# A change to a kernel

A Trainium2 kernel in Tile for eight cores. Each change is traced through the code before it is run; then its result is given, and at the end why.

## The inputs

From the reference program:

~~~python
kernel_name = 'mk_xattn_seq_d2_seqx_r8_6285d1'
~~~

The reference program's inputs, by name, type and shape, before any split over the cores:

~~~text
x: bfloat16 [4, 256, 512]
ctx_4096: bfloat16 [4, 1601, 512]
fside_BxSxS_0: bfloat16 [4, 256, 256]
~~~

## The kernel

This version passes the check below.

~~~python
from contextlib import ExitStack
from concourse import bass, mybir
from concourse.libnrt import get_dma_mask_from_physical, PhysicalAddress, logical_to_physical_core_id
from concourse.masks import make_identity
F32 = mybir.dt.float32
BF16 = mybir.dt.bfloat16
ACT = mybir.ActivationFunctionType
OP = mybir.AluOpType
POOL = mybir.EngineType.Pool
SP = mybir.EngineType.SP
ACTE = mybir.EngineType.Activation
BIG = -(2.0**100)
NODE = 128
def input_shard_spec():
    b = (("core_a", "core_b"), None, None)
    return {"x": b, "ctx_4096": b}
def _target(arm, rank):
    lg = arm.logical
    dst = lg - lg % 8 + rank
    phys = logical_to_physical_core_id(dst % NODE, arm.node_id_4 & 1, trn_type="TRN2")
    pa = PhysicalAddress.from_phys(phys)
    assert phys // 8 == arm.pa.phys // 8
    return pa, get_dma_mask_from_physical(arm.pa.phys, phys)
def _mask_from(arm, src, dst):
    lg = arm.logical - arm.logical % 8
    phys = [
        logical_to_physical_core_id((lg + r) % NODE, arm.node_id_4 & 1, trn_type="TRN2") for r in (src, dst)
    ]
    return get_dma_mask_from_physical(*phys)
def _arms(tc, *engines):
    for arm in tc.SwitchCoreId(list(engines), n=2 * NODE):
        yield arm, arm.logical % 8
def kernel(tc, ins, outs):
    nc = tc.nc
    x, ctx, w = ins["x"], ins["ctx_4096"], ins["fside_BxSxS_0"]
    out = outs[0]
    with (
        tc.sbuf_pool(name="const", bufs=1) as const,
        tc.sbuf_pool(name="work", bufs=2) as work,
        tc.psum_pool(name="ps", bufs=1) as ps,
        ExitStack() as stack,
    ):
        c_sb = const.tile([128, 12, 512], BF16, name="c_sb")
        c_tail = const.tile([128, 512], BF16, name="c_tail")
        x_sb = const.tile([128, 2, 256], BF16, name="x_sb")
        w_sb = const.tile([128, 4, 2, 256], BF16, name="w_sb")
        at_own = [const.tile([128, 4, 128], BF16, name=f"at_own{t}") for t in range(2)]
        zt = [[const.tile([128, 256], BF16, name=f"zt{b}_{t}") for t in range(2)] for b in range(8)]
        zp = [[const.tile([128, 256], BF16, name=f"zp{b}_{t}") for t in range(2)] for b in range(8)]
        s_own = const.tile([128, 2, 256], BF16, name="s_own")
        s_peer = const.tile([128, 2, 256], BF16, name="s_peer")
        mine = const.tile([128, 2, 256], BF16, name="mine")
        gat = [const.tile([128, 2, 256], BF16, name=f"gat{b}") for b in range(8)]
        cuts = [(0, 1), (1, 3), (3, 6), (6, 9), None, (9, 11), (11, 12)]
        main = ctx[0, 0:1536, :].rearrange("(p k) m -> p k m", k=12)
        for cut in cuts:
            if cut is None:
                nc.sync.dma_start(out=c_tail[0:65, :], in_=ctx[0, 1536:1601, :])
            else:
                nc.sync.dma_start(out=c_sb[:, cut[0] : cut[1], :], in_=main[:, cut[0] : cut[1], :])
        h_sp = nc.sync.partition_id() % 2
        xr = x[0].rearrange("(c p) n -> p c n", p=128)
        nc.sync.dma_start(out=x_sb[:], in_=xr[:, :, bass.ds(h_sp * 256, 256)])
        nc.sync.dma_start(out=w_sb[:], in_=w.rearrange("b (o p) i -> p b o i", p=128))
        h_pe = nc.tensor.partition_id() % 2
        h_act = nc.scalar.partition_id() % 2
        junk = const.tile([128, 512], BF16, name="junk")
        neg_half = const.tile([128, 128], BF16, name="neg_half")
        ident_f = const.tile([128, 128], F32, name="ident_f")
        ident = const.tile([128, 128], BF16, name="ident")
        big_i = const.tile([128, 128], BF16, name="big_i")
        nc.vector.memset(junk[:], 0.0)
        nc.vector.memset(neg_half[:], -0.5)
        make_identity(nc, ident_f[:])
        cc = stack.enter_context(
            tc.collective(
                replica_groups=[list(range(8))],
                shared_outs=[t[:] for z in zp for t in z] + [s_peer[:]] + [t[:] for t in gat],
                sems=25,
            )
        )
        z_sems, f_sems, s_sem = cc.sems[0:16], cc.sems[16:24], cc.sems[24]
        def send_pair(moves):
            for arm, rank in _arms(tc, POOL):
                pa, mask = _target(arm, rank ^ 1)
                for dst, src, sem in moves:
                    cc.remote_dma(
                        dst, src, remote_sem=sem, pid=pa.pnc, routing_id=pa.rid, dma_engine_mask=mask
                    )
            for dst, src, sem in moves:
                cc.wait_inc(sem, 16, acquire=[dst])
        banks = [f"bank{i}" for i in range(8)]
        def psum(i, shape, dt=F32):
            return ps.tile(shape, dt, name=f"ps{i}", tag=banks[i])
        stack.enter_context(
            tc.manual_schedule(
                engines={mybir.EngineType.PE, mybir.EngineType.DVE, mybir.EngineType.Activation}
            )
        )
        nc.vector.tensor_copy(ident[:], ident_f[:])
        nc.vector.tensor_scalar(out=big_i[:], in0=ident_f[:], scalar1=BIG, scalar2=None, op0=OP.mult)
        warm = psum(7, [128, 512])
        for _ in range(5):
            nc.tensor.matmul(warm[:], junk[:, 0:128], junk[:], start=True, stop=True)
        g = [psum(t, [128, 512]) for t in range(2)]
        sq = const.tile([128, 13, 256], F32, name="sq")
        nc.vector.memset(sq[:, 12, :], 0.0)
        def gram(k, first=False):
            c = c_sb[:, k, :] if k < 12 else c_tail[0:65, :]
            for t in range(2):
                nc.tensor.matmul(
                    g[t][:], c[:, bass.ds(h_pe * 256 + t * 128, 128)], c,
                    start=first, stop=False, skip_group_check=True,
                )
        def add(o, a, b):
            nc.vector.tensor_tensor(sq[:, o, :], sq[:, a, :], sq[:, b, :], op=OP.add)
        for cut in cuts:
            if cut is None:
                nc.scalar.square(sq[0:65, 12, :], c_tail[0:65, bass.ds(h_act * 256, 256)])
                gram(12)
            else:
                nc.scalar.square(sq[:, cut[0] : cut[1], :], c_sb[:, cut[0] : cut[1], bass.ds(h_act * 256, 256)])
                for k in range(*cut):
                    gram(k, first=(k == 0))
        add(0, 0, 1)
        add(0, 0, 2)
        add(0, 0, 3)
        add(0, 0, 4)
        add(0, 0, 5)
        add(6, 6, 7)
        add(0, 0, 8)
        add(0, 0, 6)
        add(0, 0, 12)
        add(0, 0, 9)
        add(0, 0, 10)
        add(0, 0, 11)
        nc.vector.tensor_copy(s_own[:, 0, :], sq[:, 0, :])
        nc.vector.tensor_tensor(s_own[:, 1, :], sq[:, 0, :], s_own[:, 0, :], op=OP.subtract)
        send_pair([(s_peer[:], s_own[:], s_sem)])
        for s, off in ((s_own, h_pe * 256), (s_peer, 256 - h_pe * 256)):
            for t in range(2):
                for q in range(2):
                    nc.tensor.matmul(
                        g[t][:, bass.ds(off, 256)], neg_half[:], s[:, q, :], start=False,
                        stop=(s is s_peer and q == 1), skip_group_check=True,
                    )
        wt = const.tile([128, 4, 2, 256], BF16, name="wt")
        def turn_w(b):
            tp = psum(6 + b % 2, [128, 2, 256], BF16)
            for i in range(2):
                for o in range(2):
                    nc.tensor.transpose(
                        tp[:, i, o * 128 : (o + 1) * 128], w_sb[:, b, o, i * 128 : (i + 1) * 128], ident[:]
                    )
            nc.scalar.copy(wt[:, b, :, :], tp[:])
        def lrelu(dst, src):
            nc.vector.scalar_tensor_tensor(out=dst, in0=src, scalar=0.01, in1=src, op0=OP.mult, op1=OP.max)
        pf = const.tile([128, 2, 128], BF16, name="pf")
        pq = const.tile([128, 2, 128], BF16, name="pq")
        for t, p in ((0, pf), (1, pq)):
            lrelu(p[:], x_sb[:, :, t * 128 : (t + 1) * 128])
        turn_w(0)
        pts = [psum(2 + t, [128, 2, 128]) for t in range(2)]
        for t in range(2):
            for o in range(2):
                nc.tensor.matmul(
                    pts[t][:, o, :], ident[:], x_sb[:, o, t * 128 : (t + 1) * 128],
                    start=(o == 0), stop=True, skip_group_check=True,
                )
        def adjacency():
            m8 = [work.tile([128, 8], F32, name="m8") for _ in range(2)]
            r = [work.tile([128, 512], BF16, name="r") for _ in range(2)]
            for t in range(2):
                nc.vector.max(out=m8[t][:], in_=g[t][:])
            for t in range(2):
                nc.vector.match_replace(
                    out=r[t][:], in_to_replace=m8[t][:], in_values=g[t][:], imm_value=BIG
                )
            for t in range(2):
                tp = psum(t, [128, 4, 128])
                for j in range(4):
                    off = (h_pe * 256 + j * 128) if j < 2 else (256 - h_pe * 256 + (j - 2) * 128)
                    nc.tensor.matmul(
                        tp[:, j, :], r[t][:, bass.ds(off, 128)], ident[:], start=(j == 0), stop=(j != t),
                        skip_group_check=True,
                    )
                    if j == t:
                        nc.tensor.matmul(
                            tp[:, j, :], ident[:], big_i[:], start=False, stop=True, skip_group_check=True
                        )
                nc.scalar.activation(at_own[t][:], tp[:], ACT.Relu, scale=1.0 / BIG)
        for blk in range(8):
            b = blk % 4
            zf = psum(4, [128, 256])
            zs = psum(5, [128, 256])
            if blk == 0:
                for z, p in ((zf, pf), (zs, pq)):
                    for i in range(2):
                        nc.tensor.matmul(z[:], p[:, i, :], wt[:, b, i, :], start=(i == 0), stop=(i == 1))
            else:
                xf = work.tile([128, 2, 128], BF16, name="xf")
                xs = work.tile([128, 128], BF16, name="xs")
                pos = work.tile([128, 128], BF16, name="pos")
                lin = work.tile([128, 128], BF16, name="lin")
                pf = work.tile([128, 2, 128], BF16, name="pfw")
                pq = work.tile([128, 128], BF16, name="pqw")
                nc.scalar.copy(xf[:], pts[0][:])
                nc.vector.tensor_scalar(
                    out=pos[:], in0=pts[1][:, 0, :], scalar1=0.99, scalar2=0.0, op0=OP.mult, op1=OP.max
                )
                nc.scalar.mul(lin[:], pts[1][:, 0, :], 0.01)
                lrelu(pf[:], xf[:])
                nc.scalar.copy(xs[:], pts[1][:, 1, :])
                lrelu(pq[:], xs[:])
                nc.tensor.matmul(zs[:], pos[:], wt[:, b, 0, :], start=True, stop=False)
                nc.tensor.matmul(zs[:], lin[:], wt[:, b, 0, :], start=False, stop=False)
                for i in range(2):
                    nc.tensor.matmul(zf[:], pf[:, i, :], wt[:, b, i, :], start=(i == 0), stop=(i == 1))
                nc.tensor.matmul(zs[:], pq[:], wt[:, b, 1, :], start=False, stop=True)
            (nc.scalar.mul if blk == 0 else nc.vector.tensor_scalar_mul)(zt[blk][0][:], zf[:], 1.0 / 9.0)
            nc.scalar.mul(zt[blk][1][:], zs[:], 1.0 / 9.0)
            send_pair([(zp[blk][t][:], zt[blk][t][:], z_sems[2 * blk + t]) for t in range(2)])
            if blk == 0:
                for q in range(1, 4):
                    turn_w(q)
                adjacency()
            zall = zt[blk] + zp[blk]
            if blk == 0:
                order = [(j, t) for t in range(2) for j in range(4)]
            else:
                order = [(0, 0), (0, 1), (1, 0), (1, 1), (2, 0), (3, 0), (2, 1), (3, 1)]
            for j, t in order:
                for o in range(2):
                    nc.tensor.matmul(
                        pts[t][:, o, :], zall[j][:, o * 128 : (o + 1) * 128], at_own[t][:, j, :],
                        start=False, stop=(j == 3), skip_group_check=True,
                    )
        nc.scalar.copy(mine[:, :, 0:128], pts[0][:])
        nc.vector.tensor_copy(mine[:, :, 128:256], pts[1][:])
        for arm, rank in _arms(tc, POOL, SP, ACTE):
            if rank == 0:
                for r in range(1, 8):
                    inc = _mask_from(arm, r, 0).bit_count()
                    cc.wait_inc(f_sems[r], inc, acquire=[gat[r][:]])
                order = [[2, 4, 6, 5], [3, 7], [1]]
                nc.sync.dma_start(out=out[0].rearrange("(o p) (h n) -> p h o n", p=128, h=2)[:, 0], in_=mine[:])
                for q, eng in zip(order, (nc.sync, nc.scalar, nc.gpsimd)):
                    for r in q:
                        dst = out[r // 2].rearrange("(o p) (h n) -> p h o n", p=128, h=2)
                        eng.dma_start(out=dst[:, r % 2], in_=gat[r][:])
            else:
                pa, mask = _target(arm, 0)
                cc.remote_dma(
                    gat[rank][:], mine[:], remote_sem=f_sems[rank], pid=pa.pnc,
                    routing_id=pa.rid, dma_engine_mask=mask,
                )
~~~

## The check

Each version is built for the chip and then run in the instruction-level simulator with its race detector on. The run must end, and the outputs must be finite and agree with the reference within bounds. A version can fail by a data race, a semaphore race, a deadlock, NaN or inf, wrong values, a read of memory that it has not written, or a refusal by the build. The simulator fills memory that was never written with NaN and refuses most reads of bytes that still belong to an earlier tile. Tile gives a tile its slot at its first write; tiles of one tag take their slots in the order in which the code first writes them, while other ready work may be reordered; a deadlock over slots is found when the kernel is built.

## Change 1, to the kernel above

~~~diff
--- before.py
+++ after.py
@@ -47,10 +47,10 @@
         at_own = [const.tile([128, 4, 128], BF16, name=f"at_own{t}") for t in range(2)]
         zt = [[const.tile([128, 256], BF16, name=f"zt{b}_{t}") for t in range(2)] for b in range(8)]
         zp = [[const.tile([128, 256], BF16, name=f"zp{b}_{t}") for t in range(2)] for b in range(8)]
-        s_own = const.tile([128, 2, 256], BF16, name="s_own")
-        s_peer = const.tile([128, 2, 256], BF16, name="s_peer")
+        s_own = [const.tile([128, 256], BF16, name=f"s_own{q}") for q in range(2)]
+        s_peer = [const.tile([128, 256], BF16, name=f"s_peer{q}") for q in range(2)]
         mine = const.tile([128, 2, 256], BF16, name="mine")
-        gat = [const.tile([128, 2, 256], BF16, name=f"gat{b}") for b in range(8)]
+        gat = [const.tile([128, 2, 256], BF16, name=f"gat{r}") for r in range(8)]
         cuts = [(0, 1), (1, 3), (3, 6), (6, 9), None, (9, 11), (11, 12)]
         main = ctx[0, 0:1536, :].rearrange("(p k) m -> p k m", k=12)
         for cut in cuts:
@@ -75,11 +75,11 @@
         cc = stack.enter_context(
             tc.collective(
                 replica_groups=[list(range(8))],
-                shared_outs=[t[:] for z in zp for t in z] + [s_peer[:]] + [t[:] for t in gat],
-                sems=25,
+                shared_outs=[t[:] for z in zp for t in z] + [t[:] for t in s_peer + gat[1:]],
+                sems=14,
             )
         )
-        z_sems, f_sems, s_sem = cc.sems[0:16], cc.sems[16:24], cc.sems[24]
+        z_sems, s_sems, f_sems = cc.sems[0:4], cc.sems[4:6], cc.sems[6:14]
         def send_pair(moves):
             for arm, rank in _arms(tc, POOL):
                 pa, mask = _target(arm, rank ^ 1)
@@ -122,31 +122,31 @@
                 nc.scalar.square(sq[:, cut[0] : cut[1], :], c_sb[:, cut[0] : cut[1], bass.ds(h_act * 256, 256)])
                 for k in range(*cut):
                     gram(k, first=(k == 0))
+        add(1, 1, 2)
+        add(3, 3, 4)
         add(0, 0, 1)
-        add(0, 0, 2)
+        add(3, 3, 5)
         add(0, 0, 3)
-        add(0, 0, 4)
-        add(0, 0, 5)
-        add(6, 6, 7)
+        nc.gpsimd.tensor_tensor(sq[:, 6, :], sq[:, 6, :], sq[:, 7, :], op=OP.add)
         add(0, 0, 8)
+        add(0, 0, 12)
+        add(9, 9, 10)
         add(0, 0, 6)
-        add(0, 0, 12)
+        add(9, 9, 11)
         add(0, 0, 9)
-        add(0, 0, 10)
-        add(0, 0, 11)
-        nc.vector.tensor_copy(s_own[:, 0, :], sq[:, 0, :])
-        nc.vector.tensor_tensor(s_own[:, 1, :], sq[:, 0, :], s_own[:, 0, :], op=OP.subtract)
-        send_pair([(s_peer[:], s_own[:], s_sem)])
-        for s, off in ((s_own, h_pe * 256), (s_peer, 256 - h_pe * 256)):
+        nc.vector.tensor_copy(s_own[0][:], sq[:, 0, :])
+        nc.vector.tensor_tensor(s_own[1][:], sq[:, 0, :], s_own[0][:], op=OP.subtract)
+        send_pair([(s_peer[q][:], s_own[q][:], s_sems[q]) for q in range(2)])
+        def norms(s, off, last):
             for t in range(2):
                 for q in range(2):
                     nc.tensor.matmul(
-                        g[t][:, bass.ds(off, 256)], neg_half[:], s[:, q, :], start=False,
-                        stop=(s is s_peer and q == 1), skip_group_check=True,
+                        g[t][:, bass.ds(off, 256)], neg_half[:], s[q][:], start=False,
+                        stop=(last and q == 1), skip_group_check=True,
                     )
         wt = const.tile([128, 4, 2, 256], BF16, name="wt")
-        def turn_w(b):
-            tp = psum(6 + b % 2, [128, 2, 256], BF16)
+        def turn_w(b, bank):
+            tp = psum(bank, [128, 2, 256], BF16)
             for i in range(2):
                 for o in range(2):
                     nc.tensor.transpose(
@@ -155,18 +155,19 @@
             nc.scalar.copy(wt[:, b, :, :], tp[:])
         def lrelu(dst, src):
             nc.vector.scalar_tensor_tensor(out=dst, in0=src, scalar=0.01, in1=src, op0=OP.mult, op1=OP.max)
-        pf = const.tile([128, 2, 128], BF16, name="pf")
-        pq = const.tile([128, 2, 128], BF16, name="pq")
-        for t, p in ((0, pf), (1, pq)):
-            lrelu(p[:], x_sb[:, :, t * 128 : (t + 1) * 128])
-        turn_w(0)
-        pts = [psum(2 + t, [128, 2, 128]) for t in range(2)]
+        p0 = [const.tile([128, 2, 128], BF16, name=f"p0_{t}") for t in range(2)]
         for t in range(2):
-            for o in range(2):
-                nc.tensor.matmul(
-                    pts[t][:, o, :], ident[:], x_sb[:, o, t * 128 : (t + 1) * 128],
-                    start=(o == 0), stop=True, skip_group_check=True,
-                )
+            lrelu(p0[t][:], x_sb[:, :, t * 128 : (t + 1) * 128])
+        norms(s_own, h_pe * 256, False)
+        turn_w(0, 4)
+        turn_w(1, 5)
+        norms(s_peer, 256 - h_pe * 256, True)
+        turn_w(2, 6)
+        turn_w(3, 7)
+        xf_ps = psum(2, [128, 2, 128])
+        xc_ps = psum(3, [128, 128])
+        xd_ps = psum(6, [128, 128])
+        xps = [[xf_ps[:, 0, :], xf_ps[:, 1, :]], [xc_ps[:], xd_ps[:]]]
         def adjacency():
             m8 = [work.tile([128, 8], F32, name="m8") for _ in range(2)]
             r = [work.tile([128, 512], BF16, name="r") for _ in range(2)]
@@ -177,77 +178,86 @@
                     out=r[t][:], in_to_replace=m8[t][:], in_values=g[t][:], imm_value=BIG
                 )
             for t in range(2):
-                tp = psum(t, [128, 4, 128])
+                tps = [psum(t, [128, 4, 128])] if t == 0 else [psum(1, [128, 2, 128]), psum(7, [128, 2, 128])]
+                per = 4 // len(tps)
                 for j in range(4):
                     off = (h_pe * 256 + j * 128) if j < 2 else (256 - h_pe * 256 + (j - 2) * 128)
+                    dst = tps[j // per][:, j % per, :]
                     nc.tensor.matmul(
-                        tp[:, j, :], r[t][:, bass.ds(off, 128)], ident[:], start=(j == 0), stop=(j != t),
+                        dst, r[t][:, bass.ds(off, 128)], ident[:], start=(j % per == 0), stop=(j != t),
                         skip_group_check=True,
                     )
                     if j == t:
-                        nc.tensor.matmul(
-                            tp[:, j, :], ident[:], big_i[:], start=False, stop=True, skip_group_check=True
-                        )
-                nc.scalar.activation(at_own[t][:], tp[:], ACT.Relu, scale=1.0 / BIG)
+                        nc.tensor.matmul(dst, ident[:], big_i[:], start=False, stop=True, skip_group_check=True)
+                if t == 0:
+                    nc.scalar.activation(at_own[0][:], tps[0][:], ACT.Relu, scale=1.0 / BIG)
+                else:
+                    nc.scalar.activation(at_own[1][:, 0:2, :], tps[0][:], ACT.Relu, scale=1.0 / BIG)
+                    nc.vector.tensor_scalar(
+                        out=at_own[1][:, 2:4, :], in0=tps[1][:], scalar1=1.0 / BIG, scalar2=0.0,
+                        op0=OP.mult, op1=OP.max,
+                    )
         for blk in range(8):
             b = blk % 4
             zf = psum(4, [128, 256])
             zs = psum(5, [128, 256])
             if blk == 0:
-                for z, p in ((zf, pf), (zs, pq)):
+                for z, p in ((zf, p0[0]), (zs, p0[1])):
                     for i in range(2):
                         nc.tensor.matmul(z[:], p[:, i, :], wt[:, b, i, :], start=(i == 0), stop=(i == 1))
-            else:
-                xf = work.tile([128, 2, 128], BF16, name="xf")
-                xs = work.tile([128, 128], BF16, name="xs")
-                pos = work.tile([128, 128], BF16, name="pos")
-                lin = work.tile([128, 128], BF16, name="lin")
-                pf = work.tile([128, 2, 128], BF16, name="pfw")
-                pq = work.tile([128, 128], BF16, name="pqw")
-                nc.scalar.copy(xf[:], pts[0][:])
+                nc.scalar.mul(zt[blk][0][:], zf[:], 1.0 / 9.0)
+            else:
+                xa, xb, xd, pos, lin, pa, pb, pd = (
+                    work.tile([128, 128], BF16, name=n) for n in ("xa", "xb", "xd", "pos", "lin", "pa", "pb", "pd")
+                )
+                nc.scalar.copy(xa[:], xps[0][0])
+                nc.scalar.copy(xb[:], xps[0][1])
                 nc.vector.tensor_scalar(
-                    out=pos[:], in0=pts[1][:, 0, :], scalar1=0.99, scalar2=0.0, op0=OP.mult, op1=OP.max
-                )
-                nc.scalar.mul(lin[:], pts[1][:, 0, :], 0.01)
-                lrelu(pf[:], xf[:])
-                nc.scalar.copy(xs[:], pts[1][:, 1, :])
-                lrelu(pq[:], xs[:])
+                    out=pos[:], in0=xps[1][0], scalar1=0.99, scalar2=0.0, op0=OP.mult, op1=OP.max
+                )
+                nc.scalar.copy(xd[:], xps[1][1])
+                nc.scalar.mul(lin[:], xps[1][0], 0.01)
+                lrelu(pa[:], xa[:])
+                lrelu(pb[:], xb[:])
+                lrelu(pd[:], xd[:])
                 nc.tensor.matmul(zs[:], pos[:], wt[:, b, 0, :], start=True, stop=False)
+                nc.tensor.matmul(zf[:], pa[:], wt[:, b, 0, :], start=True, stop=False)
                 nc.tensor.matmul(zs[:], lin[:], wt[:, b, 0, :], start=False, stop=False)
-                for i in range(2):
-                    nc.tensor.matmul(zf[:], pf[:, i, :], wt[:, b, i, :], start=(i == 0), stop=(i == 1))
-                nc.tensor.matmul(zs[:], pq[:], wt[:, b, 1, :], start=False, stop=True)
-            (nc.scalar.mul if blk == 0 else nc.vector.tensor_scalar_mul)(zt[blk][0][:], zf[:], 1.0 / 9.0)
+                nc.tensor.matmul(zf[:], pb[:], wt[:, b, 1, :], start=False, stop=True)
+                nc.tensor.matmul(zs[:], pd[:], wt[:, b, 1, :], start=False, stop=True)
+                nc.vector.tensor_scalar_mul(zt[blk][0][:], zf[:], 1.0 / 9.0)
             nc.scalar.mul(zt[blk][1][:], zs[:], 1.0 / 9.0)
-            send_pair([(zp[blk][t][:], zt[blk][t][:], z_sems[2 * blk + t]) for t in range(2)])
+            send_pair([(zp[blk][t][:], zt[blk][t][:], z_sems[2 * (blk % 2) + t]) for t in range(2)])
             if blk == 0:
-                for q in range(1, 4):
-                    turn_w(q)
+                for t in range(2):
+                    for o in range(2):
+                        nc.tensor.matmul(
+                            xps[t][o], ident[:], x_sb[:, o, t * 128 : (t + 1) * 128],
+                            start=(t + o != 1 or t == 1), stop=True, skip_group_check=True,
+                        )
                 adjacency()
             zall = zt[blk] + zp[blk]
             if blk == 0:
                 order = [(j, t) for t in range(2) for j in range(4)]
             else:
-                order = [(0, 0), (0, 1), (1, 0), (1, 1), (2, 0), (3, 0), (2, 1), (3, 1)]
+                order = [(j, t) for j in range(4) for t in range(2)]
             for j, t in order:
                 for o in range(2):
                     nc.tensor.matmul(
-                        pts[t][:, o, :], zall[j][:, o * 128 : (o + 1) * 128], at_own[t][:, j, :],
+                        xps[t][o], zall[j][:, o * 128 : (o + 1) * 128], at_own[t][:, j, :],
                         start=False, stop=(j == 3), skip_group_check=True,
                     )
-        nc.scalar.copy(mine[:, :, 0:128], pts[0][:])
-        nc.vector.tensor_copy(mine[:, :, 128:256], pts[1][:])
+        nc.scalar.copy(mine[:, :, 0:128], xf_ps[:])
+        nc.vector.tensor_copy(mine[:, 0, 128:256], xc_ps[:])
+        nc.vector.tensor_copy(mine[:, 1, 128:256], xd_ps[:])
         for arm, rank in _arms(tc, POOL, SP, ACTE):
             if rank == 0:
                 for r in range(1, 8):
-                    inc = _mask_from(arm, r, 0).bit_count()
-                    cc.wait_inc(f_sems[r], inc, acquire=[gat[r][:]])
-                order = [[2, 4, 6, 5], [3, 7], [1]]
-                nc.sync.dma_start(out=out[0].rearrange("(o p) (h n) -> p h o n", p=128, h=2)[:, 0], in_=mine[:])
-                for q, eng in zip(order, (nc.sync, nc.scalar, nc.gpsimd)):
-                    for r in q:
+                    cc.wait_inc(f_sems[r], _mask_from(arm, r, 0).bit_count(), acquire=[gat[r][:]])
+                for ranks, eng in (((0, 2, 5, 3), nc.sync), ((1, 4, 6, 7), nc.scalar)):
+                    for r in ranks:
                         dst = out[r // 2].rearrange("(o p) (h n) -> p h o n", p=128, h=2)
-                        eng.dma_start(out=dst[:, r % 2], in_=gat[r][:])
+                        eng.dma_start(out=dst[:, r % 2], in_=gat[r][:] if r else mine[:])
             else:
                 pa, mask = _target(arm, 0)
                 cc.remote_dma(
~~~

### Trace

1. Hunks in diff order.
- `s_own` and `s_peer` become two `[128, 256]` tiles each. `gat` names only rename the loop variable.
- `shared_outs` lists `s_peer + gat[1:]`. The semaphores go from 25 to 14: `z_sems` 0..3, `s_sems` 4..5, `f_sems` 6..13.
- The column-square sum becomes a tree with one `nc.gpsimd.tensor_tensor` on planes 6 and 7.
- The norm matmuls go into `norms`. `turn_w` takes a bank: 4, 5, 6, 7.
- `pts` (banks 2, 3) becomes `xf_ps` (bank 2), `xc_ps` (3) and `xd_ps` (6).
- Adjacency for t=1 splits over banks 1 and 7, evacuated by ScalarE and VectorE.
- The block body has separate half tiles, interleaved groups and z semaphore index `2 * (blk % 2) + t`. Seed matmuls move into block 0.
- `mine` is filled by three copies. Output DMAs run on two queues, with `mine` standing in for rank 0.

2. Is every plane summed once? By hand: plane 1 = 1+2; 3 = 3+4; 0 = 0..2; 3 = 3..5; 0 = 0..5; GpSimd 6 = 6+7; then 0 takes 8, 12, 9 = 9+10, 6 (which is 6+7), 9 = 9..11, and finally 9. That gives planes 0..12, each once. Plane 12 has the full memset, then rows 0:65 from the square.

3. The GpSimd add reads and writes fp32 SBUF, with no PSUM operand, so it is legal. Its inputs come from the ScalarE square of cut (6, 9), and `add(0, 0, 6)` reads its result, both tracked through tile `sq`. Could Pool sit in `send_pair`'s wait before doing this add? The first send reads `s_own`, which derives from `add(0, 0, 6)`, so the add must come first. Both inputs start in partition 0, so the different-quadrant condition does not arise.

4. `s_own[0]` is written by `tensor_copy`, `s_own[1]` by the subtract. Both are sent to `s_peer[q]` with `s_sems[q]`, each used once and waited for 16. `norms` reads `s[q][:]`, full 256 columns, matching `bass.ds(off, 256)`. The offsets for own and peer halves are unchanged.

5. Semaphore reuse is the large question. Block 0 uses sems 0, 1; block 1 uses 2, 3; block 2 uses 0, 1 again; block 7 uses 2, 3. Can the peer's block 2 increment reach sem 0 or 1 before the local block 0 wait is met? The peer's `zt[2]` derives from its `xps` after block 1, and every `xps[t][o]` takes j = 0..3 of `zall = zt[blk] + zp[blk]`. So the peer has passed both waits for block 1, which the local core fed. Local `zt[1][0]` comes from `xps[0][*]` and `zt[1][1]` from `xps[1][*]`, each summed over j=2 and j=3 of block 0, so both `zp[0]` acquires came first.

6. The same chain at a middle trip: wait 3 → matmuls 3 → send 4 → peer wait 4 → peer matmuls → peer send 5. The last is wait 5 → send 6 → peer wait 6 → peer send 7. At most one pair of increments per semaphore is outstanding, so full 16s cannot mix between blocks. `wait_inc(sem, 16, ...)` is called repeatedly on one semaphore; its internal counting is not printed. The name and the inc argument read as the next amount expected, and the ordering holds under either cumulative or decrementing counting.

7. Do the z data buffers alias? `zt` and `zp` remain one tile per block and half, so no buffer is reused with the semaphores.

8. PSUM tags. Bank 4: `turn_w(0)`, then `zf` eight times. Bank 5: `turn_w(1)`, then `zs`. Bank 6: `turn_w(2)`, then `xd_ps`, whose first write is the block 0 seed. Bank 7: `warm`, `turn_w(3)`, then the second tile for t=1. Banks 0 and 1: `g[t]`, then the adjacency tiles. No earlier tile is accessed after its successor's first write: `turn_w` ends with `nc.scalar.copy`, and `g[t]` ends with `match_replace`. No slot cycle.

9. Is `xd_ps` disturbed for the remaining life of the kernel? No `psum(6, ...)` or `turn_w` call follows it, and `xf_ps` and `xc_ps` own banks 2 and 3 alone.

10. Seed flags `start=(t + o != 1 or t == 1)`: (0,0) true, (0,1) false, (1,0) true, (1,1) true. Bank 2 is cleared once and its second half finds clear bits, so it overwrites; banks 3 and 6 are each cleared. The Trainium skill's PSUM page gives exactly this rule for groups sharing a bank. Matmuls complete in program order, and later updates use `start=False` onto set bits.

11. Adjacency t=1: `per` = 2; j=0 starts bank 1, j=1 overwrites without start and the `big_i` diagonal is added to it, j=2 starts bank 7, j=3 follows. For t=0, `per` = 4 and start only at j=0. `at_own[1][:, 0:2, :]` and `[:, 2:4, :]` cover all four j. The VectorE form computes max(x/BIG, 0), the same as Relu with that scale; 1/BIG is -2^-100, a normal fp32. It has one PSUM input, which is legal.

12. Block body: zs takes pos, lin (plane 0 weights) and pd (plane 1); zf takes pa and pb. 0.99·max(x,0) + 0.01·x is the leaky form. zf and zs interleave but sit in banks 4 and 5, so one `start` does not clear the other's bits. Bank 3 is read by VectorE (`pos`) and ScalarE (`lin`); Tile serialises engines on one bank.

13. Engine-order deadlock? PE now has `norms(s_own)`, turns 0 and 1, `norms(s_peer)`, turns 2 and 3. The exchange needs only `s_own` from VectorE and Pool, neither of which needs PE there. ScalarE order xa, xb, xd, lin against VectorE pos, pa, pb, pd has only forward edges. In adjacency, VectorE's last op needs PE results from `r`, written earlier on VectorE.

14. Work tiles of the body in blocks 1 to 7: eight names, one each per block, bufs=2, all consumed within the block. Rebinding `pa` is harmless, since the last arm reassigns it and `send_pair` has its own local.

15. Tail: `mine` columns 0:128 come from `xf_ps`, 128:256 of plane 0 from `xc_ps`, plane 1 from `xd_ps`: fully written. Ranks 0, 2, 5, 3 and 1, 4, 6, 7 cover 0..7 once. `gat[0]` is neither written nor read; its remote writes come only from ranks 1..7, all into `gat[1:]`. The `f_sems` slice has eight entries, so index 7 is valid and distinct from `z_sems`.

16. Weighing: no step reached a fault. The riskiest new access is the second use of `z_sems[0]` and `z_sems[1]` in block 2. It is closed by `zall = zt[blk] + zp[blk]` feeding every `xps[t][o]`, which forces a send to follow both waits of the block before. The remaining doubt is the unprinted counting inside `wait_inc` and the never-written `gat[0]`. The forecast is a pass.

Verdict before the run: it passes the check (chance of passing: 84 in 100).

### Result

The version passed the check.

## Why change 1 passed

A near version failed with a semaphore race:

~~~text
concourse.bass_interp.WorkerRaceCondition: Worker process crashed during simulation: 3 (exit code 1), 5 (exit code 1), 6 (exit code 1), 8 (exit code 1)
Worker 3 raised bass_rust.SemaphoreRace: PE (I-6195) waits for semaphore $101 collective_0_88 >= 16, which can be met by core 3 (I-822) (incremented it to 16) and also by core 3 (I-1406) (incremented it to 32): on hardware the wait may pass after either.
(The other workers' errors are in this exception's `raised`, and on stderr.)
~~~

From that version to this one:

~~~diff
--- before.py
+++ after.py
@@ -77,8 +77,8 @@
                 replica_groups=[list(range(8))],
                 shared_outs=[t[:] for z in zp for t in z] + [t[:] for t in s_peer + gat[1:]],
-                sems=12,
+                sems=14,
             )
         )
-        z_sems, s_sems, f_sems = cc.sems[0:2], cc.sems[2:4], cc.sems[4:12]
+        z_sems, s_sems, f_sems = cc.sems[0:4], cc.sems[4:6], cc.sems[6:14]
         def send_pair(moves):
             for arm, rank in _arms(tc, POOL):
@@ -228,5 +228,5 @@
                 nc.vector.tensor_scalar_mul(zt[blk][0][:], zf[:], 1.0 / 9.0)
             nc.scalar.mul(zt[blk][1][:], zs[:], 1.0 / 9.0)
-            send_pair([(zp[blk][t][:], zt[blk][t][:], z_sems[t]) for t in range(2)])
+            send_pair([(zp[blk][t][:], zt[blk][t][:], z_sems[2 * (blk % 2) + t]) for t in range(2)])
             if blk == 0:
                 for t in range(2):
~~~

One thing must hold for each reused semaphore: a later increment must be ordered after the earlier wait, or after the increments that this wait counts. The riskiest place is `z_sems[2 * (blk % 2) + t]`, where blocks 0 and 2 share a slot.

`wait_inc` holds no engine; the PE reads of `zp[blk][t]` wait. The peer's block 2 send needs its `xps` after block 1, whose j = 2, 3 matmuls read its `zp[1]`. That data is the local `zt[1]`, computed from local `xps` after the j = 2, 3 reads of `zp[0]`. So the local block 0 waits precede the block 2 increments, and the same chain serves every later block.

The near version used `z_sems[t]`, so blocks 0 and 1 shared a slot. Of the local z tiles, the peer's block 1 send needs only `zt[0]`, sent before the local PE waits for `zp[0]`. Nothing orders that second increment after the local wait, or after the block 0 increments that the wait counts. The message matches: PE waits for `>= 16`, which can be met at 16 or at 32. Only the z slots receive more than one send, so the increments to 16 and to 32 are those of blocks 0 and 1. The deciding fact, that this wait can be met by either of two increments, comes from the message; the ordering comes from the code.

On a chip. No chip run of this version is shown, and a pass in the simulator leaves that open.

The trace in hindsight. The forecast was right. Step 5 decided it: the peer's block 2 send follows a local send of `zt[1]`, which follows both local `zp[0]` reads. Step 6 carried that chain to block 7 correctly. Step 6 left open how `wait_inc` counts; the near version's message shows a running count, 16 then 32, and a wait for 16. Its doubt about unprinted counting was a reliance on unseen code. The other doubt, `gat[0]`, was already closed by `in_=gat[r][:] if r else mine[:]`, and the pass agrees. The trace did not examine reuse in adjacent blocks, the distance at which the near version fails.

To carry over. When a pairwise exchange reuses semaphores across rounds, check that the peer's next increment on the same slot depends on data sent after the local wait for the earlier round, or is ordered after the increments that this wait counts; here one round apart fails and two rounds apart holds.
